# A change to a kernel

A Trainium2 kernel in raw Bass. Each change is traced through the code before it is run; then its result is given, and at the end why.

## The inputs

The reference program's inputs, by name, type and shape:

~~~text
x: float32 [64, 64, 256]
cond_1024: float32 [64, 256]
L0_cond_Wx: float32 [256, 1024]
L0_cond_Wh: float32 [256, 1024]
L0_cond_b: float32 [1024]
L0_ffn_w_gate: float32 [768, 256]
L0_ffn_w_up: float32 [768, 256]
L0_ffn_w_down: float32 [256, 768]
L1_cond_Wx: float32 [256, 256]
L1_cond_Wh: float32 [256, 256]
L1_cond_b: float32 [256]
L1_ffn_router_w: float32 [256, 8]
L1_ffn_router_b: float32 [8]
L1_ffn_sw1: float32 [256, 512]
L1_ffn_sb1: float32 [512]
L1_ffn_sw2: float32 [512, 256]
L1_ffn_sb2: float32 [256]
L1_ffn_rw1: float32 [8, 256, 512]
L1_ffn_rb1: float32 [8, 512]
L1_ffn_rw2: float32 [8, 512, 256]
L1_ffn_rb2: float32 [8, 256]
~~~

## The kernel

This version passes the check below. Parts that the changes do not touch are left out, as marked.

~~~python
from contextlib import ExitStack
import concourse.bass as bass
from concourse import mybir
ALU = mybir.AluOpType
ACT = mybir.ActivationFunctionType
AX = mybir.AxisListType
F32 = mybir.dt.float32
F16 = mybir.dt.float16
I16 = mybir.dt.int16
U16 = mybir.dt.uint16
I32 = mybir.dt.int32
U32 = mybir.dt.uint32
ds = bass.ds
P = 128
N = 64
T = 64
D = 256
KD = D // P
SC = KD * N
TILES = T // 2
GATES = 4 * D
# ... lines 22 to 24 left out
HT = H1 // P
E = 8
SLOTS = E + 1
SUPERS = 8
SUPER_T = T // SUPERS
CH = 4
PAIRS = TILES // 2
NEXT = ((0, 1), (2, 3), (4,), (5,))
RNN_FROM = 5
UP_LEAD = 3
RNN_SLOTS = 3
EARLY = (PAIRS - RNN_FROM) * RNN_SLOTS
LAG = 3
# ... lines 38 to 44 stand in the diff
BLOCKS = CH * IT
WBLK = 32
PIECES = 3 * I0 // P
QMAX = 32767.0
TINY = 1e-12
WS = 256.0
BIAS_SLOTS0 = GATES // P
BIAS_SLOTS1 = D // P
GATE_ORDER = [2, 3, 0, 1, 6, 7, 4, 5]
XRING = 4
AHEAD = XRING - 1
STEPS = 2 * XRING
# ... lines 57 to 65 left out
HALVES = 2
UROWS = HALVES * P
UNITS = T * N * TOP_K // UROWS + E - 1
DUMMY = E - 1
ROW = 2 * D + 2 * (SLOTS + 1)
W_AT = D
DST_AT = D + SLOTS
RING = 4
TURNS = -(-UNITS // RING)
LAST = UNITS - RING * (TURNS - 1)
NOWHERE = 1.0e6
K_DST, K_LANE, K_BASE, K_UNIT = 0, TILES, TILES + HALVES, TILES + HALVES + E
K_TRASH = K_UNIT + UNITS
K_ORDER = K_TRASH + RING * HALVES
K_COLS = K_ORDER + E
def mixed_layers(nc, a, rows_dram, out):
    with ExitStack() as ctx:
        def sb(name, shape, dt):
            return ctx.enter_context(nc.sbuf_tensor(name, shape, dt))
        def sem(name):
            return ctx.enter_context(nc.semaphore(name))
        ps = ctx.enter_context(nc.psum_tensor("ps", [P, 8, 512], F32))
        big = sb("big", [P, BLOCKS * BLOCK], F32)
        big16 = big[:, :].bitcast(F16)
        xn = sb("xn", [P, TILES, D], F32)
# ... lines 91 to 95 left out
        wt_h = sb("wt_h", [P, PIECES, D], F16)
        wt_l = sb("wt_l", [P, PIECES, D], F16)
        rx_h = sb("rx_h", [P, KD * D], F16)
        rx_l = sb("rx_l", [P, KD * D], F16)
        rh_h = sb("rh_h", [P, KD * D], F16)
        rh_l = sb("rh_l", [P, KD * D], F16)
# ... lines 102 to 116 left out
        b1_n = sb("b1_n", [SLOTS * HT, P], F32)
        b1_t = sb("b1_t", [P, SLOTS * HT], F32)
        b2_raw = sb("b2_raw", [3 * SLOTS, D], F32)
        b2_x = sb("b2_x", [3 * SLOTS, D], F16)
# ... lines 121 to 126 left out
        before = sb("before", [P, E, E], F32)
# ... lines 128 to 135 left out
        cond_n = tmp[0:N, 0:D]
# ... lines 137 to 141 left out
        b2_hi = cstate[0:3 * SLOTS, 0:D // 2].bitcast(F16)
# ... lines 143 to 148 left out
        wn = part(4096, PIECES * D).rearrange("p (q c) -> p q c", c=D)
# ... lines 150 to 177 left out
        def h1(part_, ht):
            at = H1_AT + part_ * 2048 + ht * 512
# ... lines 180 to 193 left out
        tail32 = spare[:, 1424:1424 + RING * HALVES * (SLOTS + 1)].rearrange("p (u h c) -> p u h c", u=RING, h=HALVES)
        xtail = spare[:, 1424:1424 + RING * HALVES * (SLOTS + 1)].bitcast(F16).rearrange("p (u h c) -> p u h c", u=RING, h=HALVES)
        tiles_i = spare[:, 144:144 + E].bitcast(I32)
        fill_i = spare[:, 152:152 + HALVES * E].bitcast(U32)
        dst_i = spare[:, 176:176 + HALVES * RING].bitcast(U32)
# ... lines 199 to 201 left out
        UNIT_AT = H1_AT + 2 * HT * 512
        xrt = [big16[:, UNIT_AT + u * XT:UNIT_AT + (u + 1) * XT] for u in range(RING)]
        H = HT * UROWS
        H1R_AT = UNIT_AT + RING * XT
        h1r = [big16[:, H1R_AT + 2 * u * H:H1R_AT + 2 * (u + 1) * H] for u in range(2)]
        w9t = [big16[0:3 * SLOTS, H1R_AT + c * 512:H1R_AT + (c + 1) * 512] for c in range(SUPERS)]
        hfr = [tmp[:, 2048 + u * H:2048 + (u + 1) * H] for u in range(2)]
        yr = [tmp[:, u * HALVES * D:(u + 1) * HALVES * D] for u in range(RING)]
        reached = spare[:, 640:640 + UNITS * E].rearrange("p (i e) -> p i e", e=E)
        square = spare[:, 1504:1568].rearrange("p (e j) -> p e j", j=E)
        d_cond, d_wx, d_wh, d_b, d_rnn, d_moe_small, d_base = (
            sem(s) for s in ("d_cond", "d_wx", "d_wh", "d_b", "d_rnn", "d_moe_small", "d_base"))
        d_stage = [sem(f"d_stage{i}") for i in range(2)]
        d_x2 = [sem(f"d_x2_{i}") for i in range(4)]
        d_ffn = [sem(f"d_ffn{i}") for i in range(3)]
        d_x = [sem(f"d_x{i}") for i in range(len(X_CHUNKS) - 1)]
# ... lines 218 to 223 stand in the diff
        f_done, ig_done, o_done = sem("f_done"), sem("ig_done"), sem("o_done")
        f_tanh, ig_tanh, o_tanh, c_tanh = sem("f_tanh"), sem("ig_tanh"), sem("o_tanh"), sem("c_tanh")
        fc_done, ig_prod, c_done, hs_done, hmax_done = (
            sem(s) for s in ("fc_done", "ig_prod", "c_done", "hs_done", "hmax_done"))
        x_high, x_low, x_used = sem("x_high"), sem("x_low"), sem("x_used")
        bias_ps, bias_kept, fig_preset, o_preset = (
            sem(s) for s in ("bias_ps", "bias_kept", "fig_preset", "o_preset"))
        x_turned = [sem(f"x_turned{i}") for i in range(XRING)]
        wq_step = sem("wq_step")
        w_tr, wt_hi_done, wt_lo_done = sem("w_tr"), sem("wt_hi_done"), sem("wt_lo_done")
        m_col, m_row, m_top, m_all, m_step = (sem(s) for s in ("m_col", "m_row", "m_top", "m_all", "m_step"))
        xq_int, xq_hi, xq_lo = sem("xq_int"), sem("xq_hi"), sem("xq_lo")
# ... lines 236 to 251 left out
        table, result_go = sem("table"), sem("result_go")
        u_load = [sem(f"u_load{i}") for i in range(RING)]
        u_turned = [sem(f"u_turned{i}") for i in range(RING)]
        u_out = [sem(f"u_out{i}") for i in range(RING)]
        u_up, u_gelu, u_hi, u_lo, u_down, u_y, u_dst = (
            sem(s) for s in ("u_up", "u_gelu", "u_hi", "u_lo", "u_down", "u_y", "u_dst"))
# ... lines 258 to 269 left out
        TABLE_STEPS = 11 + 16 + HALVES
# ... lines 271 to 286 left out
        def w0_parts():
            for hi, lo, raw, scale in ((wx_h, wx_l, wx_raw, WS), (wh_h, wh_l, wh_raw, WS / 2)):
                hv, lv, rv = (v.rearrange("p (k c) -> p k c", k=KD) for v in (hi, lo, raw))
                for c0, c1, f in ((0, 3 * D, 0.5), (3 * D, 4 * D, 1.0)):
# ... lines 291 to 295 left out
        def _(sp):
            sp.dma_start(cond_n[:, :], a["cond_1024"]).then_inc(d_cond, 16)
            def load_x(i):
                j0, j1 = X_CHUNKS[i:i + 2]
                for tt in range(2):
                    sp.dma_start(xn[tt * N:(tt + 1) * N, j0:j1, :],
                                 x_dram.rearrange("n (j tt) d -> tt n j d", tt=2)[tt, :, j0:j1, :]).then_inc(d_x[i], 16)
            load_x(0)
            for dst, name, done in ((wx_raw, "L0_cond_Wx", d_wx), (wh_raw, "L0_cond_Wh", d_wh)):
                sp.dma_start(dst.rearrange("p (k c) -> p k c", k=KD),
                             a[name].rearrange("(k p) c -> p k c", p=P)).then_inc(done, 16)
            def turn_x(j):
                sp.wait_ge(x_low, j + 1)
                if j >= XRING:
                    sp.wait_ge(x_used, j - XRING + 1)
# ... lines 311 to 319 stand in the diff
            load_x(3)
            sp.dma_start(wn[:, 0:IT, :], a["L0_ffn_w_gate"].rearrange("(q p) c -> p q c", p=P)).then_inc(d_ffn[0], 16)
            turn_x(4)
            for j in range(5, 12):
                turn_x(j)
            load_x(4)
            turn_x(12)
            sp.dma_start(wn[:, IT:2 * IT, :], a["L0_ffn_w_up"].rearrange("(q p) c -> p q c", p=P)).then_inc(d_ffn[1], 16)
            turn_x(13)
            sp.dma_start(wn[:, 2 * IT:3 * IT, :].rearrange("p (o s) c -> p o (s c)", o=KD),
                         a["L0_ffn_w_down"].rearrange("(o p) c -> p o c", p=P)).then_inc(d_ffn[2], 16)
            for j in range(14, TILES):
                turn_x(j)
            for dst, name in ((rx_raw, "L1_cond_Wx"), (rh_raw, "L1_cond_Wh")):
                sp.dma_start(dst.rearrange("p (k c) -> p k c", k=KD),
                             a[name].rearrange("(k p) c -> p k c", p=P)).then_inc(d_rnn, 16)
            sp.dma_start(wr_raw[:, :].rearrange("p (k c) -> p k c", k=KD),
                         a["L1_ffn_router_w"].rearrange("(k p) c -> p k c", p=P)).then_inc(d_rnn, 16)
            sp.dma_start(rb_all[:, :], a["L1_ffn_router_b"].rearrange("(a e) -> a e", a=1).broadcast_to([P, E])).then_inc(d_rnn, 16)
            sp.dma_start(consts[:, :], a["consts"]).then_inc(d_const, 16)
            sp.dma_start(b1_n[0:E * HT, :], a["L1_ffn_rb1"].rearrange("e (h c) -> (e h) c", c=P)).then_inc(d_moe_small, 16)
            sp.dma_start(b1_n[E * HT:SLOTS * HT, :], a["L1_ffn_sb1"].rearrange("(h c) -> h c", c=P)).then_inc(d_moe_small, 16)
            for g in range(0, 3 * SLOTS, SLOTS):
                sp.dma_start(b2_raw[g:g + E, :], a["L1_ffn_rb2"]).then_inc(d_moe_small, 16)
                sp.dma_start(b2_raw[g + E:g + SLOTS, :], a["L1_ffn_sb2"].rearrange("(a c) -> a c", a=1)
# ... lines 345 to 347 left out
            def store_base(s):
                sp.wait_ge(added, 2 * s + 3)
                for tt in range(2):
                    sp.dma_start(out_rows[tt, :, 4 * s:4 * s + 4, :],
                                 xn[tt * N:(tt + 1) * N, 4 * s:4 * s + 4, :]).then_inc(d_base, 16)
            def load_part(i):
# ... lines 354 to 358 left out
                if i >= 2:
                    sp.wait_ge(e_lo, i - 1)
                sp.dma_start(stage[i % 2].rearrange("p (k c) -> p k c", k=HT if m else KD), src).then_inc(d_stage[i % 2], 16)
            for n in range(PAIRS):
                if n == RNN_FROM:
                    for early_ in (2, 3):
                        sp.wait_ge(d_x2[early_], 32)
                if n >= RNN_FROM - 1 and n - RNN_FROM + 1 < EARLY_PARTS:
                    load_part(n - RNN_FROM + 1)
                sp.wait_ge(x2_lo, n + 1)
                for dst, src in ((xh_t, x2h[x2_slot(n)]), (xl_t, x2l[x2_slot(n)])):
                    sp.dma_start_transpose(dst[:, 2 * n:2 * n + 2, :, :].rearrange("p j k c -> p (j k) c"),
# ... lines 371 to 373 left out
            for s in range(4):
                store_base(s)
            sp.wait_ge(table, TABLE_STEPS)
            sp.wait_ge(d_dummy, 16)
            for s in range(SUPERS):
                sp.wait_ge(d_rows[s], 128)
            def load(i, u):
                tile = sp.value_load(unit_i[0:1, 1, ds(i, 1)], min_val=0, max_val=E * REGION // UROWS + DUMMY - 1)
                sp.dma_start_transpose(xrt[u].bitcast(I16).rearrange("p (q r) -> p q r", r=UROWS),
                                       rows_dram.rearrange("(a r) c -> a r c", r=UROWS)[
                                           ds(tile, 1), :, 0:2 * D].rearrange("a r c -> (a r) c")).then_inc(u_turned[u], 16)
                sp.dma_start(xtail[:, u, :, :].bitcast(I16),
# ... lines 386 to 392 stand in the diff
            for i in range(E):
                if i < RING:
                    load(i, i)
                else:
                    refill(i // RING, i % RING)
                if i == RING - 1:
                    for s in range(4, SUPERS):
                        store_base(s)
            with sp.Fori(E // RING, TURNS - 1) as g:
                for u in range(RING):
                    refill(g, u)
            for u in range(LAST):
                refill(TURNS - 1, u)
            for u in range(RING):
                sp.wait_ge(u_out[u], OUT0 + 16 * HALVES * (TURNS if u < LAST else TURNS - 1))
        @block.gpsimd
        def _(pool):
            n = 0
            def step(ins):
                nonlocal n
                n += 1
                ins.then_inc(const_step, 1)
# ... lines 415 to 434 left out
            pool.dma_start(rows_dram.rearrange("(a p) c -> p a c", p=P)[:, E * REGION // P:, :],
                           empty.bitcast(I16).unsqueeze(1).broadcast_to([P, DUMMY * HALVES, ROW])).then_inc(d_dummy, 16)
            def to_rows(src, index, done):
                pool.indirect_dma_start(rows_dram[:, :], bass.IndirectOffsetOnAxis(index, 0), src, None,
                                        bounds_check=E * REGION - 1, oob_is_err=False).then_inc(done, 16)
            def superchunk_rows(s, between=None):
                b, first = s // 2, 4 * (s % 2)
# ... lines 442 to 444 left out
                for tt in range(first, first + 4):
                    for j in range(TOP_K):
                        to_rows(rows[:, tt, :].bitcast(I16), row_j[:, b % 2, tt, j:j + 1], d_rows[s])
                    if tt == first + 2 and between is not None:
                        pool.wait_ge(filled, HALVES)
                        fill(between)
            def fill(e):
                for h in range(HALVES):
                    to_rows(empty.bitcast(I16), fill_i[:, h * E + e:h * E + e + 1], d_fill[e])
            for s in range(SUPERS - 1):
                superchunk_rows(s)
            superchunk_rows(SUPERS - 1, 0)
            for e in range(1, E):
                fill(e)
# ... lines 459 to 472 stand in the diff
                                                oob_is_err=True, compute_op=ALU.add).then_inc(u_out[u], 16)
            for u in range(RING):
                pool.dma_start(out[T * N + u * UROWS:T * N + (u + 1) * UROWS, :].rearrange("(h p) d -> p h d", p=P),
                               empty32[:, 0:D].unsqueeze(1).broadcast_to([P, HALVES, D])).then_inc(u_out[u], OUT0)
            pool.wait_ge(table, TABLE_STEPS)
            pool.wait_ge(d_base, 16 * 2 * SUPERS)
            with pool.Fori(0, TURNS - 1) as g:
                results(g, RING)
            results(TURNS - 1, LAST)
        @block.tensor
        def _(pe):
            pe.wait_ge(const_step, 3)
            pe.wait_ge(d_cond, 16)
            for k in range(KD):
                mm = pe.transpose(ps[:, 6, k * N:(k + 1) * N], cond_n[:, k * P:(k + 1) * P], ident[0:N, 0:N])
            mm.then_inc(cond_t, 1)
# ... lines 489 to 491 left out
            def biases(par):
                for bank, s0, s1 in ((0, 0, 2), (2, 2, 6), (4, 6, 8)):
                    mm = pe.matmul(ps[:, bank + par, 0:(s1 - s0) * P], brow0, sel0[:, s0 * P:s1 * P], start=True, stop=False,
                                   skip_group_check=True)
                mm.then_inc(bias_ps, 1)
            def x_part(slot, par, half):
                for s in range(4 * half, 4 * half + 4):
                    g = GATE_ORDER[s]
                    for k in range(KD):
                        cols = slice(k * GATES + g * P, k * GATES + (g + 1) * P)
                        for w, h in ((wx_h, 0), (wx_l, 0), (wx_h, 1)):
                            mm = pe.matmul(gate_ps(par, s), w[:, cols], xt[:, slot, h, k, :], start=False, stop=False,
                                           skip_group_check=True)
                if half:
                    mm.then_inc(x_used, 1)
            def h_part(t, u, par):
                def products(pairs, low):
                    for s, k in pairs:
                        g = GATE_ORDER[s]
                        cols = slice(k * GATES + g * P, k * GATES + (g + 1) * P)
                        for w in ((wh_h,) if low else (wh_h, wh_l)):
                            mm = pe.matmul(gate_ps(par, s)[:, u * N:(u + 1) * N], w[:, cols], hb[:, u, low, k * N:(k + 1) * N],
                                           start=False, stop=low == 1, skip_group_check=True)
                    return mm
# ... lines 516 to 525 left out
            def lstm_turn(i, pieces, last):
                for r in range(STEPS):
# ... lines 528 to 535 left out
                    for n, w in enumerate(pieces):
# ... lines 537 to 539 left out
                        for c in range(4):
                            mm = pe.transpose(ps[:, 6, c * P:(c + 1) * P], wd[:, c * P:(c + 1) * P], ident[:, :])
                        mm.then_inc(w_tr, 1)
# ... lines 543 to 550 left out
            x_part(0, 0, 1)
            pe.wait_ge(prep_v, PREP0)
            lstm_turn(0, (), False)
            with pe.Fori(1, 1 + LATE) as i:
                lstm_turn(i, (i - 1,), False)
            lstm_turn(6, (LATE, LATE + 1), False)
            lstm_turn(7, (LATE + 2, LATE + 3), True)
            def spread(n):
                pe.wait_ge(m_col, n + 1)
                pe.transpose(ps[0:1, 7, 0:P], colmax[:, n:n + 1], ident[:, :]).then_inc(m_row, 1)
                pe.wait_ge(m_top, n + 1)
                pe.matmul(ps[:, 7, 256 + n:257 + n], ones_row[:, :], top[:, n:n + 1],
# ... lines 563 to 569 stand in the diff
                        if first and it < 3 and before_ is not None:
                            pe.wait_ge(before_, BLOCKS + 1 + it)
# ... lines 572 to 577 stand in the diff
                                for w, x in ((wt_h, 0), (wt_l, 0), (wt_h, 1)):
                                    mm = pe.matmul(o, w[:, piece, k * P:(k + 1) * P], r[x][:, k, :, :],
                                                   start=n == 0, stop=n == 5)
                                    n += 1
                        mm.then_inc(pair_done, 1)
                        if first and it == spread_after:
                            for m in maxima:
                                spread(m)
                chunk(0, True)
                with pe.Fori(1, CH) as cc:
                    chunk(cc, False)
            spread(0)
            pe.wait_ge(wt_lo_done, PIECES // 2)
            ffn_pass(0, (pair_free_a, 0), chunk_ready=xq_lo)
# ... lines 592 to 594 left out
            def down_products(cc, j, it):
                pieces = slice(2 * IT + it // 2, 2 * IT + it // 2 + I0 // D + 1, I0 // D)
                cols = slice((it % 2) * P, (it % 2 + 1) * P)
                for h in range(2):
                    for w, x in ((wt_h, 0), (wt_l, 0), (wt_h, 1)):
                        at = (IT * cc + it) * 2 * BLOCK + x * BLOCK + (2 * j + h) * P
                        mm = pe.matmul(ps[:, j, h * D:(h + 1) * D], big16[:, ds(at, P)], w[:, pieces, cols],
                                       start=it == 0 and h == 0 and w is wt_h and x == 0,
                                       stop=it == IT - 1 and x == 1, skip_group_check=True)
                return mm
            def rnn_x(t):
# ... lines 606 to 609 left out
                pe.matmul(ps[:, 4 + t % 2, 0:SC], brow1[:, :], sel1[:, :], start=True, stop=False, skip_group_check=True)
                for o in range(KD):
                    for k in range(KD):
                        cols = slice(k * D + o * P, k * D + (o + 1) * P)
                        for w, v in ((rx_h, xh_t), (rx_l, xh_t), (rx_h, xl_t)):
                            pe.matmul(ps[:, 4 + t % 2, o * N:(o + 1) * N], w[:, cols],
                                      v[:, t // 2, k, t % 2 * N:(t % 2 + 1) * N], start=False, stop=False,
                                      skip_group_check=True)
            def rnn_h(t):
# ... lines 619 to 624 left out
                for low in (0, 1):
                    if low and t:
                        pe.wait_ge(r_lo, t)
                    for o in range(KD):
                        for k in range(KD):
                            cols = slice(k * D + o * P, k * D + (o + 1) * P)
                            for w in ((rh_h,) if low else (rh_h, rh_l)):
                                mm = pe.matmul(ps[:, 4 + t % 2, o * N:(o + 1) * N], w[:, cols], state(low, k),
                                               start=False, stop=low == 1, skip_group_check=True)
                mm.then_inc(r_sum, 1)
# ... lines 635 to 641 left out
            pe.transpose(ps[:, 6, 0:SLOTS * HT], b1_n[:, :], ident[0:SLOTS * HT, 0:SLOTS * HT]).then_inc(b1_tr, 1)
            for it in range(IT):
                pe.wait_ge(o_lo, it + 1)
                for j in range(4):
                    mm = down_products(0, j, it)
                    if it == IT - 1:
                        mm.then_inc(down, 1)
            for n in range(4, PAIRS):
# ... lines 650 to 652 left out
                for it in range(IT):
                    if n % 4 == 0:
                        pe.wait_ge(o_lo, IT * (n // 4) + it + 1)
                    mm = down_products(n // 4, n % 4, it)
                    if it == IT - 1:
                        mm.then_inc(down, 1)
                    if n >= RNN_FROM and it % 2:
                        rnn_step((n - RNN_FROM) * RNN_SLOTS + it // 2)
            def hidden_up(m):
                c, ht = m // 4, m % 4
                use = up_use(m)
                if ht == 0:
# ... lines 665 to 668 left out
                for k in range(KD):
                    for low, v in ((0, xh_t), (1, xh_t), (0, xl_t)):
                        at = E * EXP + low * 1024 + k * H1 + ht * P
                        mm = pe.matmul(ps[:, use % 3, :], big16[:, at:at + P], v[:, 4 * c:4 * c + 4, k, :],
                                       start=n == 0, stop=n == 5)
                        n += 1
                mm.then_inc(up1, 1)
            def hidden_down(m):
                c, ht = m // 4, m % 4
                pe.wait_ge(split_lo, 2 + m + 1)
                if ht == 0:
                    pe.wait_ge(added, 2 * c + 1)
                for tt in range(4):
                    for hp, wp in ((0, 0), (0, 1), (1, 0)):
                        at = E * EXP + 2048 + wp * 1024 + ht * D
                        pe.matmul(ps[:, 3 + tt // 2 * 3, (tt % 2) * D:(tt % 2 + 1) * D],
                                  h1(hp, ht)[:, tt * P:(tt + 1) * P], big16[:, at:at + D],
                                  start=ht == 0 and hp == 0 and wp == 0 and tt % 2 == 0, stop=False,
                                  skip_group_check=True)
                if ht == 3:
                    pe.wait_ge(bank_free, weight_use(c // 2) + 1)
                    for b in range(2):
                        for tt in (2 * b, 2 * b + 1):
                            mm = pe.matmul(ps[:, 3 + b * 3, (tt % 2) * D:(tt % 2 + 1) * D], w9t[c][:, tt * P:(tt + 1) * P],
                                           b2_x[:, :], start=False, stop=True, skip_group_check=True)
                        mm.then_inc(down1, 1)
            def router(b):
# ... lines 696 to 698 left out
                for tt in range(BT):
                    n = 0
                    for k in range(KD):
                        for parts, v in ((2, xh_t), (1, xl_t)):
                            mm = pe.matmul(ps[:, 7, 2 * tt * E:(2 * tt + parts) * E], v[:, BT * b + tt, k, :],
                                           wr[:, k, 0:parts, :], start=n == 0 and tt == 0, stop=n == 3,
                                           skip_group_check=True)
                            n += 1
                mm.then_inc(route, 1)
            def places(b):
                pe.wait_ge(route_c, b + 1)
                pe.matmul(ps[:, 7, PLACE_AT:PLACE_AT + BT * E], tri16[:, :], chosen[:, :, :], start=True, stop=False,
                          skip_group_check=True)
                for back in range(1, BT + 1):
                    mm = pe.matmul(ps[:, 7, PLACE_AT + back * E:PLACE_AT + (BT + 1) * E], ones16[:, :],
                                   chosen[:, 0:BT + 1 - back, :], start=False, stop=back == BT, skip_group_check=True)
                mm.then_inc(placed_sum, 1)
            def row_turn(s, b):
# ... lines 717 to 719 left out
                for t2 in range(2):
                    for part_, v in enumerate((xh_t, xl_t)):
                        for k in range(KD):
                            at = t2 * 512 + part_ * D + k * P
                            mm = pe.transpose(ps[:, use % 3, :].bitcast(F16)[:, at:at + P], v[:, 4 * s + 2 * b + t2, k, :],
                                              ident16[:, :])
                mm.then_inc(row_ps, 1)
            def weight_turn(b):
# ... lines 728 to 731 left out
                for tt in range(BT):
                    mm = pe.transpose(ps[0:3 * SLOTS, use % 3, :].bitcast(F16)[:, tt * P:(tt + 1) * P], w9x[:, tt, :],
                                      ident16[:, :])
                mm.then_inc(w9_tr, 1)
            pe.wait_ge(x2_new, PAIRS - 3)
            pe.wait_ge(b1_ready, 1)
            pe.wait_ge(e_lo, PARTS.index((E, 1)) + 1)
            for m in range(STAGES + LAG):
                t = EARLY + 2 * m
                if m == 1:
                    pe.wait_ge(x2_new, PAIRS)
                if m < STAGES:
                    hidden_up(m)
                if t < T:
# ... lines 746 to 751 stand in the diff
                    row_turn(2 * b, 0)
                    row_turn(2 * b, 1)
                if m in SECOND_AT:
# ... lines 755 to 762 stand in the diff
                    weight_turn(SECOND_AT.index(m))
            pe.wait_ge(e_lo, 2 * SLOTS)
            pe.wait_ge(table, TABLE_STEPS)
            pe.wait_ge(bank_free, STAGES + 5 * SUPERS // 2)
            pe.wait_ge(added, 2 * SUPERS + 1)
            def expert(i):
                return pe.value_load(unit_i[0:1, 0, ds(i, 1)], min_val=0, max_val=E)
            def unit_up(i, g, u, e):
                pe.wait_ge(u_turned[u], 16 * g + 16)
                for ht in range(HT):
                    if ht % 2 == 0 and not (isinstance(i, int) and i < 2):
                        pe.wait_ge(u_gelu, 2 * i - 3 + ht // 2)
                    n = 0
                    for k in range(KD):
                        for low, x in ((0, 0), (1, 0), (0, 1)):
                            at = (x * KD + k) * UROWS
                            mm = pe.matmul(ps[:, 2 * (u % 2) + ht // 2, (ht % 2) * UROWS:(ht % 2 + 1) * UROWS],
                                           big16[:, ds(e * EXP + low * 1024 + k * H1 + ht * P, P)],
                                           xrt[u][:, at:at + UROWS], start=n == 0 and ht % 2 == 0, stop=n == 5,
                                           skip_group_check=True)
                            n += 1
                    if ht % 2:
                        mm.then_inc(u_up, 1)
            def unit_down(i, u, e):
                pe.wait_ge(u_lo, 2 * i + 2)
# ... lines 788 to 802 stand in the diff
                count = LAST if last else RING
                for u in range(count):
                    i = RING * g + u
                    if not (last and u + 1 >= count):
                        then = expert(i + 1)
                        unit_up(i + 1, g + (u + 1) // RING, (u + 1) % RING, then)
                    unit_down(i, u, now)
                    now = then
            units(0, False)
            with pe.Fori(1, TURNS - 1) as g:
                units(g, False)
            units(TURNS - 1, True)
        @block.scalar
        def _(act):
            b0 = a["L0_cond_b"].rearrange("(g c) -> g c", c=P)
            b1 = a["L1_cond_b"].rearrange("(g c) -> g c", c=P)
            for half in range(2):
                at = half * BIAS_SLOTS0
# ... lines 821 to 824 left out
                at = half * BIAS_SLOTS1
                act.dma_start(braw1[at:at + BIAS_SLOTS1, :], b1).then_inc(d_b, 16)
            act.sem_inc(pair_free_a, 3)
# ... lines 828 to 841 left out
            def x_up(j, slot, turn):
                if not (isinstance(turn, int) and turn == 0):
                    act.wait_ge(x_turned[slot], 16 * turn)
                act.activation(xs[:, slot, 0, :], xn[:, ds(j, 1), :].rearrange("p a c -> p (a c)"), ACT.Copy).then_inc(x_high, 1)
            def preset(par, bank, s0, s1, done):
                act.activation(ps[:, bank + par, 0:(s1 - s0) * P], bias_rows[:, s0 * P:s1 * P], ACT.Copy).then_inc(done, 1)
            def lstm_turn(i, pieces, last=False):
                for r in range(STEPS):
# ... lines 850 to 858 left out
                    for n, w in enumerate(pieces):
# ... lines 860 to 862 left out
                        act.activation(wt_h[:, ds(2 * w, 2), :], ps[:, 6, :].rearrange("p (q c) -> p q c", q=2), ACT.Copy,
# ... lines 864 to 868 left out
            for i, (hi, lo, raw, scale) in enumerate(w0_parts()):
# ... lines 870 to 876 left out
            act.sem_inc(fig_preset, 1)
# ... lines 878 to 897 left out
            def blk(p):
                return big[:, ds(p * BLOCK, BLOCK)]
# ... lines 900 to 936 left out
            def o_integers(p, it, first):
                if not first:
# ... lines 939 to 961 left out
            act.activation(b1_t[:, :], ps[:, 6, 0:SLOTS * HT], ACT.Copy).then_inc(b1_ready, 1)
# ... lines 963 to 978 left out
            def gelu_pass(m, low):
                c, ht = m // 4, m % 4
# ... lines 981 to 983 left out
                ins = act.activation((hf[m % 2], h1(0, ht))[low], ps[:, up_use(m) % 3, :], ACT.Gelu, scale=1 / WS,
                                     bias=b1_t[:, HT * E + ht:HT * E + ht + 1])
                if low:
                    ins.then_inc(bank_free, 1)
            def rows_out(s, b):
# ... lines 989 to 991 left out
                first = 4 * (s % 2) + 2 * b
                act.activation(rows[:, first:first + 2, 0:2 * D],
# ... lines 994 to 998 left out
            def weights_out(b):
                act.wait_ge(w9_tr, b + 1)
                for c in (2 * b, 2 * b + 1):
                    ins = act.activation(w9t[c], ps[0:3 * SLOTS, weight_use(b) % 3, :].bitcast(F16)[:, c % 2 * 512:c % 2 * 512 + 512],
                                         ACT.Copy)
                ins.then_inc(bank_free, 1)
            for m in range(STAGES + LAG):
# ... lines 1006 to 1029 left out
            def unit_gelu(i, u):
                e = act.value_load(unit_i[0:1, 0, ds(i, 1)], min_val=0, max_val=E)
                for b in range(2):
# ... lines 1033 to 1035 left out
                    for ht in (2 * b, 2 * b + 1):
                        ins = act.activation(hfr[u % 2][:, ht * UROWS:(ht + 1) * UROWS],
                                             ps[:, 2 * (u % 2) + b, (ht % 2) * UROWS:(ht % 2 + 1) * UROWS], ACT.Gelu,
                                             scale=1 / WS, bias=b1_t[:, ds(HT * e + ht, 1)])
                    ins.then_inc(u_gelu, 1)
            unit_gelu(0, 0)
            def units(g, last):
                count = LAST if last else RING
                for u in range(count):
                    i = RING * g + u
                    if not (last and u + 1 >= count):
                        unit_gelu(i + 1, (u + 1) % RING)
# ... lines 1048 to 1052 left out
        def _(dve):
            dve.sem_inc(pair_free_v, 3)
            dve.sem_inc(prod, 2)
            dve.sem_inc(split_lo, 2)
            dve.sem_inc(added, 1)
            n_prep = 0
            def prep(ins):
                nonlocal n_prep
                n_prep += 1
                ins.then_inc(prep_v, 1)
# ... lines 1063 to 1086 left out
            def x_down(j, slot):
                dve.wait_ge(x_high, j + 1)
                dve.tensor_tensor(xs[:, slot, 1, :], xn[:, ds(j, 1), :].rearrange("p a c -> p (a c)"), xs[:, slot, 0, :],
# ... lines 1090 to 1103 left out
            for i, (hi, lo, raw, scale) in enumerate(w0_parts()):
# ... lines 1105 to 1109 left out
            def lstm_step(t, u, pair):
# ... lines 1111 to 1122 left out
                hi, h = hb[:, 1 - u, 0, :], hs[:, ds(t * SC, SC)]
# ... lines 1124 to 1130 left out
                if u:
                    dve.tensor_reduce(maxes[:, 0, ds(pair, 1)], hs[:, ds((t - 1) * SC, 2 * SC)], AX.X, ALU.max,
                                      apply_absolute_value=True).then_inc(hmax_done, 1)
            def lstm_turn(i, pieces, last=False):
                s16, i16 = blk_s[:, 0, :], blk_s[:, 1, :]
                for r in range(STEPS + 1):
# ... lines 1137 to 1141 left out
                    for n, w in enumerate(pieces):
                        raw = wn[:, ds(2 * w, 2), :].rearrange("p q (b c) -> p (q b) c", c=WBLK)
# ... lines 1144 to 1160 left out
                        if r == at[5]:
                            dve.wait_ge(wt_hi_done, w + 1)
                            dve.scalar_tensor_tensor(out=wt_l[:, ds(2 * w, 2), :],
                                                     in0=ps[:, 6, :].rearrange("p (q c) -> p q c", q=2), scalar=WS,
                                                     in1=wt_h[:, ds(2 * w, 2), :], op0=ALU.mult,
# ... lines 1166 to 1188 left out
            def mstep(ins):
                nonlocal n_step
                n_step += 1
                ins.then_inc(m_step, 1)
# ... lines 1193 to 1223 left out
            def blk(p):
                return big[:, ds(p * BLOCK, BLOCK)]
            def abs_max(out_, in_):
                return dve.tensor_reduce(out_, in_, AX.X, ALU.max, apply_absolute_value=True)
            with dve.Fori(0, CH) as cc:
                for it in range(IT):
                    dve.wait_ge(pair_free_a, 3 + IT * cc + it + 1)
                    abs_max(maxes[:, 1, ds(IT * cc + it, 1)], blk(IT * cc + it)).then_inc(gate_max, 1)
# ... lines 1232 to 1272 left out
            with dve.Fori(0, CH) as cc:
                for it in range(IT):
# ... lines 1275 to 1280 left out
                    abs_max(maxes[:, 1, ds(p, 1)], blk(p)).then_inc(prod_max, 1)
# ... lines 1282 to 1289 left out
            def o_split(p, it):
                dve.wait_ge(o_int, p + 1)
                hi = big16[:, ds(p * 2 * BLOCK, BLOCK)]
                lo = big16[:, ds(p * 2 * BLOCK + BLOCK, BLOCK)]
# ... lines 1294 to 1342 left out
            def link(ins):
                nonlocal n_route
                n_route += 1
                ins.then_inc(route_step, 1)
# ... lines 1347 to 1414 left out
            def row(ins):
                nonlocal n_table
                n_table += 1
                ins.then_inc(table, 1)
                dve.wait_ge(table, n_table)
            cnt, till, lim, over, first, end = (count[:, i, :] for i in range(6))
            unit = consts[:, K_UNIT:K_UNIT + UNITS]
            def table_fills():
# ... lines 1423 to 1425 left out
                row(dve.tensor_copy(first, tiles_i[:, :]))
                row(dve.tensor_scalar(till, first, 1.0, None, ALU.max))
                row(dve.scalar_tensor_tensor(out=lim, in0=till, scalar=float(UROWS), in1=cnt, op0=ALU.mult, op1=ALU.subtract))
                for h in range(HALVES):
# ... lines 1430 to 1434 left out
            def table_ends():
                row(dve.scalar_tensor_tensor(out=key, in0=consts[:, K_ORDER:K_ORDER + E], scalar=-1 / 16, in1=till,
                                             op0=ALU.mult, op1=ALU.add))
                row(dve.tensor_tensor(square, key.unsqueeze(1).broadcast_to([P, E, E]),
                                      key.unsqueeze(2).broadcast_to([P, E, E]), ALU.is_lt))
                row(dve.tensor_tensor(square, square, till.unsqueeze(1).broadcast_to([P, E, E]), ALU.mult))
                row(dve.tensor_reduce(first, square, AX.X, ALU.add))
                row(dve.tensor_tensor(end, first, till, ALU.add))
            def table_experts():
                row(dve.tensor_reduce(lead, till, AX.X, ALU.add))
                row(dve.tensor_scalar(lead, lead, -1.0, float(UNITS), ALU.mult, ALU.add))
                row(dve.tensor_scalar(turned, unit, lead, float(UNITS), ALU.is_lt, ALU.mult))
                row(dve.scalar_tensor_tensor(out=turned, in0=turned, scalar=lead, in1=unit, op0=ALU.subtract, op1=ALU.add))
                row(dve.tensor_tensor(reached, turned.unsqueeze(2).broadcast_to([P, UNITS, E]),
# ... lines 1449 to 1462 stand in the diff
                                             op0=ALU.add, op1=ALU.mult))
                row(dve.scalar_tensor_tensor(out=unit_f[:, 0, :], in0=unit_f[:, 0, :], scalar=REGION / UROWS, in1=turned,
                                             op0=ALU.mult, op1=ALU.add))
                row(dve.tensor_tensor(unit_i[:, 1, :], unit_f[:, 0, :], unit_f[:, 1, :], ALU.subtract))
                assert n_table == TABLE_STEPS, n_table
            for m in range(STAGES + LAG):
                t = EARLY + 2 * m
                if t < T:
                    rnn_low(t)
                if m in BATCH_AT:
                    logits(BATCH_AT.index(m))
                if m - 1 in BATCH_AT:
# ... lines 1475 to 1477 left out
                if t + 1 < T:
                    rnn_low(t + 1)
                if m in BATCH_AT:
                    top_two(BATCH_AT.index(m))
                if m - 1 in BATCH_AT:
                    places(BATCH_AT.index(m - 1))
                if m in SECOND_AT:
                    tails(2 * SECOND_AT.index(m) + 1)
                if m == TABLE_AT[0]:
                    table_fills()
                if m == TABLE_AT[1]:
                    table_ends()
# ... lines 1490 to 1495 stand in the diff
                if m in FILL_AT:
                    part_low(EARLY_PARTS + FILL_AT.index(m))
            def unit_split(i, u):
                for b in range(2):
                    n = 2 * i + b
                    cols = slice(b * 2 * UROWS, (b + 1) * 2 * UROWS)
                    dve.wait_ge(u_gelu, n + 1)
                    if b == 0 and not (isinstance(i, int) and i < 2):
                        dve.wait_ge(u_down, i - 1)
                    hi, lo = h1r[u % 2][:, 0:H][:, cols], h1r[u % 2][:, H:2 * H][:, cols]
                    dve.tensor_copy(hi, hfr[u % 2][:, cols]).then_inc(u_hi, 1)
                    dve.wait_ge(u_hi, n + 1)
# ... lines 1508 to 1524 stand in the diff
                for u in range(count):
                    i = RING * g + u
                    if not (last and u + 1 >= count):
                        unit_split(i + 1, (u + 1) % RING)
                    unit_result(i, g, u)
            units(0, False)
            with dve.Fori(1, TURNS - 1) as g:
                units(g, False)
            units(TURNS - 1, True)
_INS = ['x', 'cond_1024', 'L0_cond_Wx', 'L0_cond_Wh', 'L0_cond_b', 'L0_ffn_w_gate', 'L0_ffn_w_up', 'L0_ffn_w_down',
        'L1_cond_Wx', 'L1_cond_Wh', 'L1_cond_b', 'L1_ffn_router_w', 'L1_ffn_router_b', 'L1_ffn_sw1', 'L1_ffn_sb1',
        'L1_ffn_sw2', 'L1_ffn_sb2', 'L1_ffn_rw1', 'L1_ffn_rb1', 'L1_ffn_rw2', 'L1_ffn_rb2']
def kernel(**inputs):
# ... lines 1538 to 1550 left out
    k[:, K_LANE:K_LANE + HALVES] = lanes[:, None] + P * _np.arange(HALVES)
# ... lines 1552 to 1554 left out
    k[:, K_TRASH:K_ORDER] = T * N + lanes[:, None] + P * _np.arange(RING * HALVES)
# ... lines 1556 to 1558 left out
    out = nc.dram_tensor("out_0", (T * N + RING * UROWS, D), F32, kind="ExternalOutput").ap()
    mixed_layers(nc, args, rows, out)
    r = _run(nc, [arrays], core_ids=[0])
    return r.results[0]["out_0"][0:T * N].reshape(N, T, D)
~~~

## The check

Each version is built for the chip and then run in the instruction-level simulator with its race detector on. The run must end, and the outputs must be finite and agree with the reference within bounds. A version can fail by a data race, a semaphore race, a deadlock, NaN or inf, wrong values, a read of memory that it has not written, or a refusal by the build. The simulator fills memory that was never written with NaN and refuses most reads of bytes that still belong to an earlier tile.

## Change 1, to the kernel above

~~~diff
--- before.py
+++ after.py
@@ -38,7 +38,7 @@
 STAGES = 4 * SUPERS
 BATCH_AT = (0, 4, 9, 16)
 SECOND_AT = (2, 7, 11, 18)
-TABLE_AT = (18, 19, 20, 21)
+TABLE_AT = (18, 19, 21, 22, 23)
 BT = 8
 PLACE_AT = 128
 BLOCK = 1024
@@ -218,6 +218,7 @@
         const_step = sem("const_step")
         cond_t = sem("cond_t")
         prep_v = sem("prep_v")
+        u_half, u_down_a = sem("u_half"), sem("u_down_a")
         h_hi = sem("h_hi")
         h_lo = sem("h_lo")
         w0_hi = sem("w0_hi")
@@ -311,9 +312,9 @@
                 sp.dma_start_transpose(xt[:, j % XRING, :, :, :].rearrange("p h k c -> p (h k) c"),
                                        xs[:, j % XRING, :, :].rearrange("p h d -> p (h d)")
                                        ).then_inc(x_turned[j % XRING], 16)
-            load_x(1)
             turn_x(0)
             turn_x(1)
+            load_x(1)
             load_x(2)
             turn_x(2)
             turn_x(3)
@@ -386,7 +387,7 @@
                              rows_dram.rearrange("(a h p) c -> p a h c", h=HALVES, p=P)[
                                  :, ds(tile, 1), :, 2 * D:ROW].rearrange("p a h c -> p (a h) c")).then_inc(u_load[u], 16)
             def refill(g, u):
-                sp.wait_ge(u_dst, RING * g + u - RING + 1)
+                sp.wait_ge(u_y, RING * g + u - RING + 1)
                 load(RING * g + u, u)
             for e in range(E):
                 sp.wait_ge(d_fill[e], 16 * HALVES)
@@ -459,14 +460,14 @@
             def results(g, count):
                 for u in range(count):
                     i = RING * g + u
-                    pool.wait_ge(u_y, i + 1)
-                    pool.wait_ge(u_dst, i + 1)
                     first = pool.value_load(unit_i[0:1, 2, ds(i, 1)], min_val=0, max_val=UNITS)
                     for s in range(RING):
                         pool.wait_ge(u_out[s], (first + (RING - 1 - s)) // RING * (16 * HALVES) + OUT0)
-                    pool.sem_inc(result_go, 1)
+                    pool.wait_ge(u_dst, i + 1)
                     for h in range(HALVES):
                         at = HALVES * u + h
+                        pool.wait_ge(u_y if h else u_half, i + 1)
+                        pool.sem_inc(result_go, 1)
                         pool.indirect_dma_start(out[:, :], bass.IndirectOffsetOnAxis(dst_i[:, at:at + 1], 0),
                                                 yr[u][:, h * D:(h + 1) * D], None,
                                                 bounds_check=T * N + RING * UROWS - 1,
@@ -563,7 +564,7 @@
                           start=True, stop=True).then_inc(m_all, 1)
             def ffn_pass(first_piece, free, before_=None, maxima=(), chunk_ready=None, spread_after=2):
                 def chunk(cc, first):
-                    if chunk_ready is not None:
+                    if chunk_ready is not None and not first:
                         pe.wait_ge(chunk_ready, 2 * cc + 2)
                     for it in range(IT):
                         pe.wait_ge(free[0], free[1] + 1 + IT * cc + it)
@@ -572,6 +573,8 @@
                         piece = first_piece + it
                         for half in range(2):
                             o = ps[:, 2 * (it % 3) + half, :]
+                            if chunk_ready is not None and first and it == 0:
+                                pe.wait_ge(chunk_ready, half + 1)
                             r = [v[:, :, ds(16 * cc + 8 * half, 8), :] for v in (xh_v, xl_v)]
                             n = 0
                             for k in range(KD):
@@ -746,6 +749,8 @@
                     rnn_step(t)
                 if m in BATCH_AT:
                     router(BATCH_AT.index(m))
+                if m >= LAG:
+                    hidden_down(m - LAG)
                 if m - 1 in BATCH_AT:
                     b = BATCH_AT.index(m - 1)
                     places(b)
@@ -755,8 +760,6 @@
                     b = SECOND_AT.index(m)
                     row_turn(2 * b + 1, 0)
                     row_turn(2 * b + 1, 1)
-                if m >= LAG:
-                    hidden_down(m - LAG)
                 if t + 1 < T:
                     rnn_step(t + 1)
                 if m in SECOND_AT:
@@ -788,15 +791,15 @@
                 if not (isinstance(i, int) and i < 2):
                     pe.wait_ge(u_y, i - 1)
                 n = 0
-                for ht in range(HT):
-                    for hp, wp in ((0, 0), (0, 1), (1, 0)):
-                        for h in range(HALVES):
+                for h, done in enumerate((u_down_a, u_down)):
+                    for ht in range(HT):
+                        for hp, wp in ((0, 0), (0, 1), (1, 0)):
                             at = hp * H + ht * UROWS + h * P
-                            mm = pe.matmul(ps[:, 6 + u % 2, h * D:(h + 1) * D], h1r[u % 2][:, at:at + P],
+                            mm = pe.matmul(ps[:, 4 + 2 * (u % 2) + h, 0:D], h1r[u % 2][:, at:at + P],
                                            big16[:, ds(e * EXP + 2048 + wp * 1024 + ht * D, D)],
-                                           start=n == 0, stop=n >= 11 * HALVES, skip_group_check=True)
+                                           start=n % 12 == 0, stop=n % 12 == 11, skip_group_check=True)
                             n += 1
-                mm.then_inc(u_down, 1)
+                    mm.then_inc(done, 1)
             unit_up(0, 0, 0, expert(0))
             def units(g, last):
                 now = expert(RING * g)
@@ -1449,14 +1452,15 @@
                                       end.unsqueeze(1).broadcast_to([P, UNITS, E]), ALU.is_ge))
                 row(dve.tensor_tensor(begun, turned.unsqueeze(2).broadcast_to([P, UNITS, E]),
                                       first.unsqueeze(1).broadcast_to([P, UNITS, E]), ALU.is_ge))
+            def table_which():
                 row(dve.tensor_tensor(begun, begun, reached, ALU.subtract))
                 row(dve.tensor_tensor(begun, begun, consts[:, K_ORDER:K_ORDER + E].unsqueeze(1).broadcast_to([P, UNITS, E]),
                                       ALU.mult))
                 row(dve.tensor_reduce(unit_f[:, 0, :], begun, AX.X, ALU.add))
                 row(dve.tensor_scalar(unit_f[:, 0, :], unit_f[:, 0, :], -1.0, float(E), ALU.mult, ALU.add))
+            def table_units():
                 row(dve.tensor_tensor(reached, reached, till.unsqueeze(1).broadcast_to([P, UNITS, E]), ALU.mult))
                 row(dve.tensor_reduce(unit_f[:, 1, :], reached, AX.X, ALU.add))
-            def table_units():
                 row(dve.tensor_copy(unit_i[:, 0, :], unit_f[:, 0, :]))
                 row(dve.tensor_scalar(real, unit_f[:, 0, :], float(E), None, ALU.is_lt))
                 row(dve.scalar_tensor_tensor(out=unit_i[:, 2, :], in0=unit_f[:, 1, :], scalar=lead, in1=real,
@@ -1490,6 +1494,8 @@
                 if m == TABLE_AT[2]:
                     table_experts()
                 if m == TABLE_AT[3]:
+                    table_which()
+                if m == TABLE_AT[4]:
                     table_units()
                 if m >= LAG and (m - LAG) % 4 == 3:
                     add_shared((m - LAG) // 4)
@@ -1508,17 +1514,16 @@
                     dve.tensor_tensor(lo, hfr[u % 2][:, cols], hi, ALU.subtract).then_inc(u_lo, 1)
             def unit_result(i, g, u):
                 e = dve.value_load(unit_i[0:1, 0, ds(i, 1)], min_val=0, max_val=E)
-                dve.wait_ge(u_down, i + 1)
                 dve.wait_ge(u_load[u], 16 * g + 16)
                 if not (isinstance(g, int) and g == 0):
                     dve.wait_ge(u_out[u], 16 * HALVES * g + OUT0)
-                for h in range(HALVES):
-                    ins = dve.tensor_scalar(yr[u][:, h * D:(h + 1) * D], ps[:, 6 + u % 2, h * D:(h + 1) * D],
-                                            tail32[:, u, h, ds(e, 1)], None, ALU.mult)
-                ins.then_inc(u_y, 1)
                 dve.tensor_tensor(dst_i[:, HALVES * u:HALVES * (u + 1)],
                                   tail32[:, u, :, SLOTS:SLOTS + 1].rearrange("p h a -> p (h a)"),
                                   consts[:, K_TRASH + HALVES * u:K_TRASH + HALVES * (u + 1)], ALU.min).then_inc(u_dst, 1)
+                for h, done, made in ((0, u_down_a, u_half), (1, u_down, u_y)):
+                    dve.wait_ge(done, i + 1)
+                    dve.tensor_scalar(yr[u][:, h * D:(h + 1) * D], ps[:, 4 + 2 * (u % 2) + h, 0:D],
+                                      tail32[:, u, h, ds(e, 1)], None, ALU.mult).then_inc(made, 1)
             unit_split(0, 0)
             def units(g, last):
                 count = LAST if last else RING
~~~

### Trace

1. The diff, in order.
   - `TABLE_AT`: five entries instead of four, at m = 18, 19, 21, 22, 23.
   - New semaphores `u_half`, `u_down_a`.
   - SP: `load_x(1)` moves behind `turn_x(0)`, `turn_x(1)`; touches `d_x[1]`, `xn`.
   - `refill`: waits `u_y` instead of `u_dst`; `xrt`, `xtail`.
   - `results`: waits reordered, one `result_go` increment per half; `u_out`, `u_dst`, `dst_i`, `yr`.
   - `ffn_pass`: the first chunk waits `chunk_ready` per half.
   - `hidden_down` moves ahead of `places`, `row_turn`; banks 3 and 6.
   - `unit_down`: half-major order, banks 4 + 2*(u%2) + h, two increments.
   - Table functions regrouped into `table_which` and `table_units`.
   - `unit_result`: `dst_i` first, then each half with its own wait and increment.

2. Table rows. The moved `def` lines leave the order of the `row(...)` calls unchanged: four rows go to `table_which`, and `reached*till` plus its reduction move to the head of `table_units`. The total still meets `assert n_table == TABLE_STEPS`. Each row waits for its own `table` count, so DVE read-after-write is covered. Does work between m = 21 and 23 spoil the scratch? `add_shared(4)` runs at m = 22, since 19 % 4 == 3, and its body is left out. At m = 18, `add_shared(3)` already ran between `table_fills` and `table_ends`. That only suggests it leaves `till` alone; `reached` and `unit_f` across m = 22 are not shown. By their use, `added` and `store_base`, it works on `xn` and PSUM. SP, PE and Pool wait for the full `TABLE_STEPS`, and those waits sit after their loops or on other queues, so the later rows delay them without a cycle.

3. `load_x(1)`. `turn_x(1)` waits `x_low >= 2`, so tiles 0 and 1 must be in `xn` before chunk 1 is issued. Does chunk 0 hold both? `X_CHUNKS` is left out. The old order gives only X_CHUNKS[2] >= 2, X_CHUNKS[3] >= 4 and X_CHUNKS[4] >= 12. With X_CHUNKS[1] == 1 this would deadlock; with 2 or more, `turn_x(2)` still comes after chunks 1 and 2. The Activation prologue's `d_x` waits are also left out. This stays an open residue, with no printed line showing a fault.

4. First FFN chunk. `chunk_ready` is `xq_lo`. Previously both halves waited for 2; now at cc = 0, it = 0, half 0 waits 1 and half 1 waits 2. Half 0 reads `ds(0, 8)`, half 1 `ds(8, 8)`. Does one `xq_lo` increment cover eight time steps, or one k of sixteen? The producer is left out. `hs[:, ds(t * SC, SC)]` keeps both k of a step together, and 8*SC = 1024 = `BLOCK`, so a contiguous block is eight steps with both k. That fits the new wait. For it = 1, 2 and later, value 2 has already been seen. Chunks 1 to 3 keep `2 * cc + 2`.

5. `hidden_down(m - 3)` earlier on PE. Could it wait for something that needs `places` or `row_turn` of the same m?
   - `added >= 2c+1` at m = 4c+3 comes from `add_shared(c-1)` at DVE m = 4c+2, an earlier iteration.
   - `bank_free` for the weights: c = 0 needs `weight_turn(0)` at m = 2 and asks at m = 6; c = 2 needs m = 7 and asks at 14; c = 4 needs 11, asks at 22; c = 6 needs 18, asks at 30. None falls in the same iteration.
   - `split_lo`: in the old order PE ran `hidden_down(m-3)` before `rnn_step(t+1)`, so while t+1 < T the DVE split must precede `rnn_low(t+1)`. Printed before that are `rnn_low(t)` and `logits`, whose PE parts still precede `hidden_down`, plus three left-out lines. DVE `places` comes after `rnn_low(t+1)`.
   - The rotating banks `use % 3` are not used by `hidden_down`, so their counting order is unchanged.
   No cycle is visible.

6. Banks in `unit_down`. Each half counts HT*3 = 12 products, as KD*H1 = 1024 gives H1 = 512 and HT = 4. n runs 0..11 for h = 0 and 12..23 for h = 1; starts are n = 0 and 12, stops 11 and 23. Each half starts its own bank, so neither clears the other's bits, as the Trainium skill's PSUM page requires of groups open in one bank. Even units use banks 4 and 5, odd ones 6 and 7; `unit_up` uses 0 to 3.

7. Banks 4 and 5 formerly held the RNN sums. Is their last reader done before unit 0 writes? t = 63 is stepped at m = 15 (33 + 30), and `router(3)` comes at m = 16. `rnn_h(t)` takes the low part of its state after `r_lo >= t`. If the state feeds `xh_t`/`xl_t`, as the BATCH_AT schedule indicates, `router(3)` follows the bank-5 read. PE then waits `table >= TABLE_STEPS`, whose rows follow the last route. The `state` definition is left out, but the schedule closes it.

8. Reuse. Unit i waits `u_y >= i - 1`, so both halves of unit i-2 are read: the h = 0 scaling precedes h = 1 on the DVE, and the skill calls that queue strict FIFO. While DVE reads the h = 0 bank of unit i, PE writes its h = 1 bank or unit i+1's other pair. There is no bank collision. `u_down` fires after the last h = 1 product, so `unit_split`'s wait `i - 1` still frees `h1r`, including its h = 0 reads; the skill says matmuls complete in order.

9. `unit_result`. For i = 0, DVE waits `u_load[0] >= 16`, writes `dst_i[:, 0:2]`, then waits `u_down_a >= 1`, writes the yr half, increments `u_half`; then `u_down >= 1` and `u_y`. For i = 4, `u_out[0] >= 32 + OUT0` precedes both the `dst_i` and `yr` overwrites, so both scatter DMAs of unit 0 have landed. In the last turn g = 9, count = LAST = 39 - 36 = 3 (with two choices per token), and the values are i + 1 = 37..39. Operands are the same kinds as before.

10. `refill` on `u_y >= i - 3`. Does it protect `xtail[u]`? Its readers for unit i-4 are the `dst_i` operation and both scalings; the h = 1 scaling is last in the queue. Keeping `u_dst` would now be too early, as it precedes the scalings. PE reads of `xrt` precede `u_down`, which DVE awaited before `u_y`. Closed.

11. Pool. For i: the `u_out` waits concern units below `first` <= i, all issued already. Then `u_dst >= i+1`, `u_half >= i+1` for h = 0, `u_y >= i+1` for h = 1. The DMA of h = 0 reads yr columns 0..255 while DVE writes 256..511, so they are disjoint. Does the early 16 on `u_out[u]` satisfy a wait wrongly? All targets are OUT0 plus multiples of 32, and unit i+4 cannot issue on that slot before unit i reached its 32. `result_go` now rises twice per unit, to 78; no printed line waits on it.

12. Cycle check at steady state: PE `unit_down(i)` needs `u_y(i-2)`, DVE `unit_result(i-2)` needs `u_out` of i-6, and Pool needs `u_half`, `u_y` of i-6. All point backwards.

13. Weighing. No fault follows from the printed lines. The riskiest new access is PE writing banks 4 and 5, closed by `pe.wait_ge(table, TABLE_STEPS)` behind the last router. The remaining risks are unseen: the first entry of `X_CHUNKS` (a hang), then the extent of one `xq_lo` step (a race). Forecast: the version passes.

Verdict before the run: it passes the check (chance of passing: 82 in 100).

### Result

The version passed the check. It also gave the right result on a Trainium2 chip.

## Why change 1 passed

A near version failed with a data race:

~~~text
RaceCondition: Single-core race (core 0)
WRITE(wt_l) without proper synchronization with prior op READ(wt_l) which is DVE instruction #1125, but this WRITE is only synchronized with DVE instructions through #1124. The current op is SDMA packets on HWDGE queue of SP (qSPDynamicHW) engines 0,1,2,3,4,5,6,7,8,9,10,11,12,13,14,15 (#136 on engine 0).
[cut]
~~~

From that version to this one:

~~~diff
--- before.py
+++ after.py
@@ -388,5 +388,5 @@
                                  :, ds(tile, 1), :, 2 * D:ROW].rearrange("p a h c -> p (a h) c")).then_inc(u_load[u], 16)
             def refill(g, u):
-                sp.wait_ge(u_dst, RING * g + u - RING + 1)
+                sp.wait_ge(u_y, RING * g + u - RING + 1)
                 load(RING * g + u, u)
             for e in range(E):
~~~

The place where the near version breaks is `refill`, which overwrites `xtail[u]` while older work may still read it. `unit_result` now reads the tail three times: the `dst_i` operation reads the `SLOTS` column, then each half's `dve.tensor_scalar` reads `tail32[:, u, h, ds(e, 1)]`. `u_dst` is raised by the first of these.

In the kernel before the change the `dst_i` operation stood last, behind both scalings on the VectorE queue, which the Trainium skill calls strict FIFO. So `u_dst` covered them there. With `dst_i` moved first, of the increments in `unit_result` only `u_y`, raised by the last scaling, covers all three readers.

The changed `sp.wait_ge(u_y, RING * g + u - RING + 1)` asks for i - 3, so unit i - 4 has finished on that slot. The near version kept `u_dst`. Its message names a DMA write on SP's queue against DVE read #1125, ordered only through #1124. Likely #1124 is the `dst_i` operation, #1125 the h = 0 scaling and the write the `xtail` load. The buffer is named `wt_l`, presumably because `spare` lies over it; that line is left out.

The rule is in the code and the message: a wait on an increment raised by a VectorE compute instruction covers the instruction that raises it and what precedes it on that queue, not what follows. The near version on a chip: not run.

The trace in hindsight. The deciding step was 10: it named the three readers of `xtail` and said "Keeping `u_dst` would now be too early", which the near version's message bears out.



Step 13 ranked banks 4 and 5 as riskiest; the near run shows the refill wait was a real risk.

Steps 2, 3, 4, 5 and 7 rested partly on left-out lines. Step 11 took `first` <= i from table rows only partly printed. The pass settles in the simulator the doubts about `X_CHUNKS` and the extent of one `xq_lo` increment; the chip run shows only a right result.

To carry over. When operations that share a ring slot are reordered on one engine, list every reader of that slot and check that the refill's wait covers the last one in the new order: its own semaphore, or one raised by a compute instruction behind it on that queue.
